# A change to a kernel

A Trainium2 kernel in raw Bass. Each change is traced through the code before it is run; then its result is given, and at the end why.

## The inputs

The reference program's inputs, by name, type and shape:

~~~text
L0_attn_x: float32 [16, 256, 256]
L0_attn_w_q: float32 [256, 256]
L0_attn_b_q: float32 [256]
L0_attn_w_k: float32 [256, 256]
L0_attn_b_k: float32 [256]
L0_attn_w_v: float32 [256, 256]
L0_attn_b_v: float32 [256]
L0_attn_w_g: float32 [256, 256]
L0_attn_b_g: float32 [256]
L0_attn_w_o: float32 [256, 256]
L0_attn_b_o: float32 [256]
L0_attn_gn_weight: float32 [256]
L0_attn_gn_bias: float32 [256]
L0_ffn_router_w: float32 [8, 256]
L0_ffn_gate_up_proj: float32 [8, 256, 1024]
L0_ffn_down_proj: float32 [8, 512, 256]
L0_ffn_shared_gate_w: float32 [256, 512]
L0_ffn_shared_up_w: float32 [256, 512]
L0_ffn_shared_down_w: float32 [512, 256]
~~~

## The kernel

This version passes the check below. Parts that the changes do not touch are left out, as marked.

~~~python
from contextlib import ExitStack
import numpy as np
import concourse.bass as bass
from concourse import mybir
F32 = mybir.dt.float32
F32R = mybir.dt.float32r
I32 = mybir.dt.int32
ALU = mybir.AluOpType
ACT = mybir.ActivationFunctionType
X = mybir.AxisListType.X
P = 128
SEQS, SEQ, D = 16, 256, 256
# ... lines 13 to 18 left out
NTILE = SEQS * SEQ // P
KT = D // P
EXPERTS, FF = 8, 512
FT = FF // P
SLOTS = NTILE + EXPERTS - 1
# ... lines 24 to 30 left out
LAST = SLOTS - 1
HALF_FF = FF // 2
PARTED = {3: (0, 1), 4: (2, 3), 5: (4, 5), 6: (6, 7)}
SEATS = (EXPERTS - 1) * TOKENS + SLOTS * P
SEAT = 3
EPS = 1e-5
# ... lines 37 to 39 left out
def build(nc, x, w_q, b_q, w_k, b_k, w_v, b_v, w_g, b_g, w_o, b_o, gn_w, gn_b, router_w,
          gate_up, down, sh_gate, sh_up, sh_down, x_t, rotation, squares, token_seats, free_seats, out):
    ctx = ExitStack()
    with ctx:
        def scratch(name, shape, dt=F32):
            return nc.dram_tensor(name, shape, dt, kind="Internal").ap()
        def f32(ap):
            return ap.bitcast(F32)
# ... lines 48 to 56 left out
        before = sb("before", [P, P], F32R)
        ones = sb("ones", [P, P], F32R)
        priority = sb("priority", [P, EXPERTS])
        slot_no = sb("slot_no", [P, SLOTS])
# ... lines 61 to 89 left out
        slot_e = sb("slot_e", [P, SLOTS])
        slot_ei = sb("slot_ei", [P, SLOTS], I32)
        slot_r = sb("slot_r", [P, SLOTS])
        slot_row = sb("slot_row", [P, SLOTS])
        slot_ri = sb("slot_ri", [P, SLOTS], I32)
        rest = sb("rest", [P, 2 * TOK - 2 * EARLY * (EXPERTS - 1) - 5 * SLOTS - 8 * EXPERTS])
# ... lines 96 to 112 left out
        seat = sb("seat", [P, SLOTS, SEAT], I32)
# ... lines 114 to 118 left out
        with places:
# ... lines 120 to 125 left out
            wqk = p_sb("wqk", [P, 2, 2, KT, D], F32R)
            wvg = p_sb("wvg", [P, 2, KT, 2 * D], F32R)
# ... lines 128 to 167 left out
        with ExitStack() as early:
            e_sb = tensors(early)
            with ExitStack() as raw:
                raw_qk = tensors(raw)("raw_qk", [P, 2, KT, D])
                raw_vg = tensors(raw)("raw_vg", [P, KT, 2 * D])
# ... lines 173 to 176 left out
        mv2 = sb("mv2", [P, 2, 2])
        ln2_e = sb("ln2_e", [P, 2])
# ... lines 179 to 194 left out
        def q_k_bank(t, s):
            if t == 0:
                return duo[3 - s // 2][:, s % 2, :]
            if t == 2:
                return duo[2 + s // 2][:, s % 2, :]
            return duo[3][:, s % 2, :]
# ... lines 201 to 207 left out
            return duo[0] if f == PAIRS - 2 else x1_duo(f)
        def xT_of(t):
            return x1T if t == 1 else xT
        def new(name):
            return ctx.enter_context(nc.semaphore(name))
        class sig:
            ident_in = new("ident_in")
            first_in = new("first_in")
            bias_in = new("bias_in")
            bias_g_in = new("bias_g_in")
            c_in = new("c_in")
            r_in = new("r_in")
            wq_in = new("wq_in")
            wk_in = new("wk_in")
            wv_in = new("wv_in")
            wg_in = new("wg_in")
            warm_ok = new("warm_ok")
            raw_in = new("raw_in")
# ... lines 226 to 232 stand in the diff
            xin = new("xin")
            xres_in = new("xres_in")
            xT_hi = new("xT_hi")
            xT_lo = new("xT_lo")
            qk_ps = new("qk_ps")
            prod_ok = new("prod_ok")
            turned_ok = new("turned_ok")
            swap_ok = new("swap_ok")
            v_ps = new("v_ps")
# ... lines 242 to 326 left out
            mv2_ok = new("mv2_ok")
            lne2_ok = new("lne2_ok")
            lnr2_ok = new("lnr2_ok")
# ... lines 330 to 345 left out
        def is_slot(s):
            return 0 <= s < SLOTS
# ... lines 348 to 355 left out
        def one(t):
            return slice(t, t + 1) if isinstance(t, int) else bass.ds(t, 1)
# ... lines 358 to 364 left out
        last_lo = dn_rest[:, (LAST - 2 + 2) % RESTS, 0:FF].rearrange("p (f n) -> p f n", f=FT)
        def last_gu(part):
            return duo[(LAST + part) % 2]
# ... lines 368 to 372 left out
        def _(sp):
# ... lines 374 to 386 left out
            sp.wait_ge(sig.xT_lo, KT)
            sp.wait_ge(sig.qk_ps, 1)
# ... lines 389 to 405 left out
            sp.dma_start(slot_no[:, :], squares[:, 4 * P + EXPERTS:4 * P + EXPERTS + SLOTS]).then_inc(sig.r_in, 16)
            o = 4 * P + EXPERTS + SLOTS
# ... lines 408 to 415 left out
            def step(t):
                if t and has(t + 1):
                    sp.wait_ge(sig.xT_lo, KT * (t + 1))
# ... lines 419 to 463 left out
            def down_parts_out(e):
                rows = slice(P * e, P * (e + 1))
# ... lines 466 to 500 left out
            for s in range(RESTS, SLOTS):
# ... lines 502 to 507 left out
                elif s >= 13 and ahead < SLOTS:
                    if ahead == EARLY:
                        sp.wait_ge(sig.plan_ok, 4)
                        sp.wait_ge(sig.scat, 16 * NTILE)
                    for _ in range(2):
                        if ahead < SLOTS:
                            seat_load(ahead)
                            ahead += 1
            for s in (SLOTS - 2, SLOTS - 1):
                landed(sp, s)
        @block.scalar
# ... lines 519 to 525 stand in the diff
            act.wait_ge(sig.zero_ok, 1)
            nc.scalar.activation(warm[:, :], minus_half[:, 0:1], ACT.Silu).then_inc(sig.warm_ok, 1)
            def x_hi(t):
                for k in range(KT):
                    act.wait_ge(sig.xin, 16 * (t + 1))
                    if t > 1:
                        act.wait_ge(sig.g_ps, KT * (t if t > 2 else t - 1))
# ... lines 533 to 540 stand in the diff
            act.wait_ge(sig.wg_in, 16)
            nc.scalar.activation(wvg[:, 0, :, D:2 * D], raw_vg[:, :, D:2 * D], ACT.Copy).then_inc(sig.w_hi, 1)
            def off_diagonal(a, j):
                act.wait_ge(sig.s_ps, 8 * a + j + 1)
                act.wait_ge(sig.av_ps, at(4 * a + j // 2 - 1))
                nc.scalar.activation(sims[:, j % 4, :, 1, :], sim_duo(a, j)[:, :, P:2 * P], ACT.Copy)\
                    .then_inc(sig.s_off, 1)
            def ret_copy(a, g):
                act.wait_ge(sig.av_ps, 4 * a + 2 * g + 2)
# ... lines 550 to 556 left out
            def x1_hi(f):
                for k in range(KT):
# ... lines 559 to 561 left out
                    if f == 0:
                        act.wait_ge(sig.g_ps, KT * 2)
                        act.wait_ge(sig.qk_ps, 4 * 2)
# ... lines 565 to 608 left out
            def expert_hi(e):
                act.wait_ge(sig.egu_in[e], 16)
                if e < 2:
                    act.wait_ge(sig.g_ps, KT * PAIRS)
                    act.wait_ge(sig.xT_lo, KT * PAIRS)
# ... lines 614 to 621 left out
                nc.scalar.activation(w_gu_hi[:, e, :, :], w_gu[:, e, :, :], ACT.Copy).then_inc(sig.ew_hi, 1)
            def down_top(e):
                act.wait_ge(sig.dn_raw_in, 16 * (e + 1))
                if e:
                    act.wait_ge(sig.dn_top_out, 16 * e)
                    act.wait_ge(sig.dn_low_ok, e)
                nc.scalar.activation(dn_top[:, :], dn_raw[:, :], ACT.Copy).then_inc(sig.dn_top_ok, 1)
            def later_weights_hi():
                act.wait_ge(sig.raw_in, 16 * 3)
# ... lines 631 to 638 stand in the diff
            for t in range(1, PAIRS + 2):
                a, f = t - 1, t - 2
                if has(a) and t != 2:
                    for j in range(6):
                        off_diagonal(a, j)
                        if t == 1 and j == 1:
                            later_weights_hi()
                    ret_copy(a, 0)
                    for j in range(6, 8):
# ... lines 648 to 701 left out
                if has(a) and t < PAIRS:
                    y_scaled(a)
                    if in_parts(a):
                        y_top(a)
                    if t == 3:
                        expert_hi(EXPERTS - 2)
                    if t in PARTED and len(PARTED[t]) > 1:
                        down_top(PARTED[t][1])
                    if t == 1:
# ... lines 711 to 718 stand in the diff
            for e in range(4):
                act.dma_start(f32(w_dn[:, e, :, :]).rearrange("p f d -> p (f d)"), dn_hi_d[P * e:P * (e + 1), :])\
                    .then_inc(sig.edn_in, 16)
            def rows_hi(s):
                if is_slot(s):
                    act.wait_ge(sig.xsT_ps, at(s + 1))
                    act.wait_ge(sig.eg_ps, at(2 * s))
                    nc.scalar.activation(xsT[:, 0, :, :], duo[3][:, 0, 0:D].rearrange("p (k n) -> p k n", k=KT),
                                         ACT.Copy).then_inc(sig.xsT_hi, 1)
            rows_hi(0)
            for s in range(LAST):
# ... lines 730 to 740 left out
            act.wait_ge(sig.eh_ok, LAST)
            for part in range(2):
                cols = slice(HALF_FF * part, HALF_FF * (part + 1))
                act.wait_ge(sig.eg_ps, 2 * LAST + 2 * part + 1)
                nc.scalar.activation(e_act[:, cols], last_gu(part)[:, 0, cols], ACT.Silu,
                                     scale=f32(seat[:, LAST, :])[:, 2:3]).then_inc(sig.e_act_ok, 1)
            for part in range(2):
                act.wait_ge(sig.ehT_ps, LAST + 1 + part)
                nc.scalar.activation(last_hi[:, 2 * part:2 * part + 2, :], last_turned(part), ACT.Copy)\
                    .then_inc(sig.ehT_ok, 1)
        @block.gpsimd
        def _(pool):
            nc.gpsimd.memset(minus_half[:, :], -0.5).then_inc(sig.zero_ok, 1)
            nc.gpsimd.memset(minus_one[:, :], -1.0).then_inc(sig.zero_ok, 1)
            nc.gpsimd.memset(inv_e[:, :], float(np.exp(-1.0))).then_inc(sig.zero_ok, 1)
            pool.wait_ge(sig.blank_ok, 1)
            pool.dma_start(xz_d[TOKENS:TOKENS + 1, :], y[0:1, 0:2, :].rearrange("p q d -> p (q d)"))\
                .then_inc(sig.zrow_out, 16)
# ... lines 759 to 768 stand in the diff
                nc.gpsimd.tensor_tensor(turned[:, g, :, :], turned[:, g, :, :], swapped[:, g, :, :], ALU.add)\
                    .then_inc(sig.turned_ok, 1)
            def second_x_lo():
                for k in range(KT):
                    pool.wait_ge(sig.xT_hi, KT + k + 1)
                    nc.gpsimd.tensor_tensor(xT_of(1)[:, 1, k, :], x_in[:, k, :], f32(xT_of(1)[:, 0, k, :]), ALU.subtract)\
                        .then_inc(sig.xT_lo, 1)
            def group_rstd(a):
                pool.wait_ge(sig.var_ok, 2 * a + 2)
                nc.gpsimd.tensor_scalar(var_e[:, :], var[:, :], EPS, None, ALU.add).then_inc(sig.eps_ok, 1)
                pool.wait_ge(sig.eps_ok, a + 1)
                pool.wait_ge(sig.rn_ok, 2 * a)
                for i in range(2):
                    half = slice(16 * i, 16 * i + 16)
                    nc.gpsimd.tensor_tensor(rstd[:, half], var_e[:, half], minus_half[:, half], ALU.pow)\
                        .then_inc(sig.rstd_ok, 1)
            def residual(a):
                pool.wait_ge(sig.c_in, 16 * 4)
                pool.wait_ge(sig.xres_in, 16 * (a + 1))
                nc.gpsimd.tensor_tensor(x_res[:, :, :], x_res[:, :, :], over(bias_o[:, :], TILES),
                                        ALU.add).then_inc(sig.xb_ok, 1)
            def norm_scales(f):
                pool.wait_ge(sig.mv_ok, TILES * (f + 1))
                nc.gpsimd.tensor_scalar(ln_e[:, :], mv[:, :, 1], EPS, None, ALU.add).then_inc(sig.lne_ok, 1)
# ... lines 793 to 800 left out
            def expert_rest(e, n):
                pool.wait_ge(sig.ew_hi, n)
                nc.gpsimd.tensor_tensor(w_gu[:, e, :, :].bitcast(F32R), w_gu[:, e, :, :], f32(w_gu_hi[:, e, :, :]),
                                        ALU.subtract).then_inc(sig.ew_lo2, 1)
            def shared_down_rest():
                pool.wait_ge(sig.wsd_hi, 1)
                nc.gpsimd.tensor_tensor(wsd_s[:, 1, :, :], wsd[:, :, :], f32(wsd_s[:, 0, :, :]), ALU.subtract)\
                    .then_inc(sig.wsd_lo, 1)
            def down_rest(e):
# ... lines 810 to 812 left out
                nc.gpsimd.tensor_tensor(dn_low[:, :], dn_raw[:, :], f32(dn_top[:, :]), ALU.subtract)\
                    .then_inc(sig.dn_low_ok, 1)
            def seat_scores(p):
# ... lines 816 to 823 left out
                nc.gpsimd.tensor_scalar(powed1[:, :], powed[:, :], 1.0, None, ALU.add).then_inc(sig.pow1_ok, 1)
# ... lines 825 to 876 left out
                known = xz_d[0:TOKENS - TOK, :] if s < EARLY else xz_d
                pool.indirect_dma_start(xz[:, s % ROWS, :], None, known,
                                        bass.IndirectOffsetOnAxis(ap=seat[:, s, 0:1], axis=0))\
                    .then_inc(sig.xz_in[s % ROWS], 16)
            def scatter(s):
                pool.wait_ge(sig.of_ok, s + 1)
                if s > 1:
                    landed(pool, s - 2)
                pool.indirect_dma_start(out, bass.IndirectOffsetOnAxis(ap=seat[:, s, 1:2], axis=0),
# ... lines 886 to 893 stand in the diff
                nc.gpsimd.tensor_tensor(ln2_r[:, b], ln2_e[:, b], minus_half[:, 0:1], ALU.pow)\
                    .then_inc(sig.lnr2_ok, 1)
            gather(0)
            gather(1)
            gather(2)
# ... lines 899 to 909 stand in the diff
                if s == 7:
                    for i in range(TURNS):
                        pool.wait_ge(sig.seat_in[i], 16 * len(range(i, EARLY, TURNS)))
                if 0 <= s - 7 < TILES:
                    seat_scatter(PAIRS - 1, s - 7)
        @block.vector
        def _(dve):
            def x_lo(t):
                for k in range(KT):
                    dve.wait_ge(sig.xT_hi, KT * t + k + 1)
                    nc.vector.tensor_tensor(xT_of(t)[:, 1, k, :], x_in[:, k, :], f32(xT_of(t)[:, 0, k, :]), ALU.subtract)\
                        .then_inc(sig.xT_lo, 1)
            def products(t, s):
                side, g = s % 2, s // 2
                dve.wait_ge(sig.qk_ps, 4 * t + ((1, 3, 2, 4)[s] if t == 0 else s + 1))
                if has(t - 1):
                    dve.wait_ge(sig.s_ps, 8 * (t - 1) + 4 * (g + 1))
                if t == 0:
                    dve.wait_ge(sig.rot_in[s], 16)
                for f, to in enumerate((turned, cross)):
                    last = nc.vector.scalar_tensor_tensor(
                        out=to[:, g, side, :].rearrange("p (b n) -> p b n", b=2),
                        in0=q_k_bank(t, s).rearrange("p (b n) -> p b n", b=2),
                        scalar=bias_qk[:, side, g:g + 1],
                        in1=over(rot[:, 4 * side + 2 * g + f, :], 2), op0=ALU.add, op1=ALU.mult)
                last.then_inc(sig.prod_ok, 1)
            def swap(t, g):
                dve.wait_ge(sig.prod_ok, 4 * t + 2 * g + 2)
                dve.wait_ge(sig.turned_ok, at(2 * (t - 1) + g + 1))
                nc.vector.stream_shuffle(swapped[:, g, :, :], cross[:, g, :, :],
                                         [(i + HALF) % HD for i in range(HD)]).then_inc(sig.swap_ok, 1)
# ... lines 941 to 947 left out
            def v_biased(t):
                for i in range(2):
                    dve.wait_ge(sig.v_ps, 2 * t + i + 1)
                    dve.wait_ge(sig.av_ps, 4 * t)
                    nc.vector.tensor_tensor(v[:, 2 * i:2 * i + 2, :], duo[0][:, i, :].rearrange("p (q n) -> p q n", q=2),
                                            over(bias_v[:, :], 2), ALU.add).then_inc(sig.v_ok, 1)
            def x1_lo(f):
                for k in range(KT):
                    dve.wait_ge(sig.x1T_hi, KT * f + k + 1)
                    nc.vector.tensor_tensor(x1T[:, 1, k, :], x1T_duo(f)[:, k, :], f32(x1T[:, 0, k, :]), ALU.subtract)\
                        .then_inc(sig.x1T_lo, 1)
            def variance(a):
                for i in range(2):
                    dve.wait_ge(sig.sq_ok, 2 * a + i + 1)
                    dve.wait_ge(sig.eps_ok, a)
                    nc.vector.tensor_reduce(var[:, 16 * i:16 * i + 16],
                                            retT[:, i, :].rearrange("p (h d) -> p h d", d=HD), X, ALU.add)\
# ... lines 965 to 982 left out
            def y_rest(a):
                for k in range(KT):
                    dve.wait_ge(sig.yT_top, KT * (a - 1) + k + 1)
                    nc.vector.tensor_tensor(yT_lo[:, k, :], yT[:, k, :], f32(yT_hi[:, k, :]), ALU.subtract)\
# ... lines 987 to 994 left out
            def h_low(f, j):
                if h_parts(f):
                    dve.wait_ge(sig.h_top, FT * f + j + 1)
                    nc.vector.tensor_tensor(hT_lo(j), s_act[:, j % 2, :], f32(hT_hi[:, j, :]), ALU.subtract)\
                        .then_inc(sig.h_rest, 1)
            def shared_sum(p, i):
# ... lines 1001 to 1003 left out
                nc.vector.tensor_tensor(
                    zs[:, 2 * i:2 * i + 2, :], duo[2][:, i, :].rearrange("p (q n) -> p q n", q=2),
                    x1_of(p)[:, 2 * i:2 * i + 2, :], ALU.add)\
                    .then_inc(sig.zs_ok, 1)
            def output_sum(a, halves=range(2)):
                for i in halves:
                    dve.wait_ge(sig.o_ps, 2 * a + i + 1)
                    dve.wait_ge(sig.xb_ok, a + 1)
                    nc.vector.tensor_tensor(
                        x_res[:, 2 * i:2 * i + 2, :], duo[3][:, i, :].rearrange("p (q n) -> p q n", q=2),
                        x_res[:, 2 * i:2 * i + 2, :], ALU.add)\
# ... lines 1015 to 1024 left out
            def expert_lo(e, n):
                dve.wait_ge(sig.ew_hi, n)
                nc.vector.tensor_tensor(w_gu[:, e, :, :].bitcast(F32R), w_gu[:, e, :, :], f32(w_gu_hi[:, e, :, :]),
                                        ALU.subtract).then_inc(sig.ew_lo, 1)
            def shared_weights_lo():
                dve.wait_ge(sig.w_hi, 5)
                nc.vector.tensor_tensor(wsgu[:, :, 1, :, :], raw_gu[:, :, :, :], f32(wsgu[:, :, 0, :, :]), ALU.subtract)\
                    .then_inc(sig.w_lo, 1)
            def later_weights_lo():
                dve.wait_ge(sig.w_hi, 7)
                nc.vector.tensor_tensor(wr[:, :, 1, :], raw_r[:, :, :], f32(wr[:, :, 0, :]), ALU.subtract)\
                    .then_inc(sig.w_lo, 1)
                nc.vector.tensor_tensor(wo_s[:, 1, :, :], wo[:, :, :], f32(wo_s[:, 0, :, :]), ALU.subtract)\
                    .then_inc(sig.w_lo, 1)
# ... lines 1039 to 1046 left out
            def counted(first_, add):
                nc.vector.tensor_tensor(count[:, :], start[:, TILES, :], region[:, :], ALU.subtract).then_inc(sig.plan, 1)
                dve.wait_ge(sig.plan, first_ + 1)
                nc.vector.tensor_scalar(count_up[:, :], count[:, :], float(add), None, ALU.add).then_inc(sig.plan, 1)
# ... lines 1051 to 1056 left out
            def plan_early():
# ... lines 1058 to 1060 left out
                nc.vector.tensor_tensor_scan(early_end[:, :], slots_f[:, :], zero[:, :], 0.0, ALU.add, ALU.add)\
                    .then_inc(sig.plan, 1)
                nc.vector.tensor_scalar(skip[:, :], slots_f[:, :], -float(P), float(TOKENS), ALU.mult, ALU.add)\
# ... lines 1064 to 1070 left out
                nc.vector.tensor_reduce(slot_e[:, 0:EARLY], passed[:, :, :], X, ALU.add).then_inc(sig.plan, 1)
                dve.wait_ge(sig.plan, 9)
                nc.vector.tensor_reduce(slot_r[:, 0:EARLY], skipped[:, :, :], X, ALU.add).then_inc(sig.plan, 1)
                dve.wait_ge(sig.plan, 11)
                nc.vector.scalar_tensor_tensor(out=slot_row[:, 0:EARLY], in0=slot_no[:, 0:EARLY], scalar=float(P),
                                               in1=slot_r[:, 0:EARLY], op0=ALU.mult, op1=ALU.add).then_inc(sig.plan, 1)
# ... lines 1077 to 1079 left out
            def plan_counts():
# ... lines 1081 to 1085 left out
                nc.vector.tensor_tensor(early_n[:, 1:EXPERTS], early_end[:, 1:EXPERTS], early_end[:, 0:EXPERTS - 1],
                                        ALU.subtract).then_inc(sig.plan, 1)
                dve.wait_ge(sig.plan, 19)
                nc.vector.tensor_tensor(count[:, :], slots_f[:, :], early_n[:, :], ALU.subtract).then_inc(sig.plan, 1)
                nc.vector.tensor_tensor(skip[:, 0:EXPERTS - 1], early_n[:, 1:EXPERTS], slots_f[:, 0:EXPERTS - 1],
                                        ALU.subtract).then_inc(sig.plan, 1)
                dve.wait_ge(sig.plan, 21)
                nc.vector.tensor_tensor_scan(slot_end[:, :], count[:, :], zero[:, :], 0.0, ALU.add, ALU.add)\
                    .then_inc(sig.plan, 1)
            def plan_late():
                late = SLOTS - EARLY
# ... lines 1097 to 1099 left out
                nc.vector.tensor_scalar(skip[:, 0:EXPERTS - 1], skip[:, 0:EXPERTS - 1], float(P), float(TOKENS),
                                        ALU.mult, ALU.add).then_inc(sig.plan, 1)
# ... lines 1102 to 1104 left out
                nc.vector.tensor_reduce(slot_e[:, EARLY:SLOTS], passed[:, 0:late, :], X, ALU.add).then_inc(sig.plan, 1)
                nc.vector.tensor_scalar(slot_row[:, EARLY:SLOTS], slot_no[:, 0:late], early_n[:, 0:1], float(P),
                                        ALU.add, ALU.mult).then_inc(sig.plan, 1)
                dve.wait_ge(sig.plan, 25)
                nc.vector.tensor_reduce(slot_r[:, EARLY:SLOTS], skipped[:, 0:late, :], X, ALU.add).then_inc(sig.plan, 1)
                dve.wait_ge(sig.plan, 28)
                nc.vector.tensor_copy(slot_ei[:, EARLY:SLOTS], slot_e[:, EARLY:SLOTS]).then_inc(sig.plan_ok, 1)
                nc.vector.tensor_tensor(slot_row[:, EARLY:SLOTS], slot_row[:, EARLY:SLOTS], slot_r[:, EARLY:SLOTS], ALU.add)\
                    .then_inc(sig.plan, 1)
                dve.wait_ge(sig.plan, 29)
                nc.vector.tensor_copy(slot_ri[:, EARLY:SLOTS], slot_row[:, EARLY:SLOTS]).then_inc(sig.plan_ok, 1)
            def choose(p):
# ... lines 1117 to 1119 left out
                nc.vector.tensor_reduce(logits[:, :, :], parts.rearrange("p q h e -> p q e h"), X, ALU.add)\
# ... lines 1121 to 1138 left out
            def find_seats(p):
# ... lines 1140 to 1142 left out
                for q in range(TILES):
                    dve.wait_ge(sig.route, at(ROUTE * p + 6 + q))
                    nc.vector.tensor_tensor(start[:, q + 1, :], start[:, q, :], totals[:, q, :], ALU.add)\
                        .then_inc(sig.route, 1)
                dve.wait_ge(sig.route, at(ROUTE * p + 10))
                nc.vector.tensor_tensor(spot[:, :, :], ranks, start[:, 0:TILES, :], ALU.add).then_inc(sig.route, 1)
# ... lines 1149 to 1152 left out
                nc.vector.tensor_reduce(place[:, :], spot[:, :, :], X, ALU.add).then_inc(sig.route, 1)
# ... lines 1154 to 1158 left out
            dve.wait_ge(sig.w_hi, 1)
            nc.vector.tensor_tensor(wqk[:, 0, 1, :, :], raw_qk[:, 0, :, :], f32(wqk[:, 0, 0, :, :]),
                                    ALU.subtract).then_inc(sig.w_lo, 1)
            def rest_of_vg(n, cols):
                dve.wait_ge(sig.w_hi, n)
                nc.vector.tensor_tensor(wvg[:, 1, :, cols], raw_vg[:, :, cols], f32(wvg[:, 0, :, cols]), ALU.subtract)\
                    .then_inc(sig.w_lo, 1)
            dve.wait_ge(sig.first_in, 16 * 2)
            products(0, 0)
            dve.wait_ge(sig.wv_in, 16)
            dve.wait_ge(sig.bias_in, 16)
            v_heads = raw_vg[:, :, 0:D].rearrange("p k (h d) -> p k h d", d=HD)
            b_heads = bias_v[:, :].rearrange("p (h d) -> p h d", d=HD)
            nc.vector.tensor_reduce(mean_v[:, :, :], v_heads, X, ALU.add).then_inc(sig.center, 1)
            nc.vector.tensor_reduce(mean_b[:, :], b_heads, X, ALU.add).then_inc(sig.center, 1)
            dve.wait_ge(sig.center, 2)
            for k in range(KT):
                nc.vector.scalar_tensor_tensor(out=v_heads[:, k], in0=each(mean_v[:, k, :], HD), scalar=-1.0 / HD,
# ... lines 1177 to 1186 stand in the diff
            swap(0, 1)
            dve.wait_ge(sig.ident_in, 16 * 2)
            for t in range(1, PAIRS + 2):
                a, f = t - 1, t - 2
                if t == 2:
                    products(t, 0)
                    products(t, 1)
                elif has(a):
                    masked(a, 0)
# ... lines 1196 to 1203 left out
                    if has(t):
                        products(t, 0)
# ... lines 1206 to 1208 left out
                    if has(t):
                        products(t, 1)
                    masked(a, 3)
                if has(t):
                    products(t, 2)
                    products(t, 3)
                    swap(t, 0)
                    swap(t, 1)
# ... lines 1217 to 1294 left out
            def rows_lo(s):
                if is_slot(s):
                    dve.wait_ge(sig.xsT_hi, at(s + 1))
                    nc.vector.tensor_tensor(xsT[:, 1, :, :], duo[3][:, 0, 0:D].rearrange("p (k n) -> p k n", k=KT),
                                            f32(xsT[:, 0, :, :]), ALU.subtract).then_inc(sig.xsT_lo, 1)
# ... lines 1300 to 1306 left out
            def hidden_lo(s):
# ... lines 1308 to 1310 left out
                nc.vector.tensor_tensor(ehT_lo[:, :, :], duo[2][:, 0, :].rearrange("p (f n) -> p f n", f=FT),
                                        f32(ehT[:, :, :]), ALU.subtract).then_inc(sig.ehT_low_ok, 1)
            def slot_sum(s):
# ... lines 1314 to 1317 left out
                down_out = duo[3][:, 0, 0:D] if s == LAST else duo[2][:, 1, 0:D]
                nc.vector.tensor_tensor(of[:, s % OUTS, :], down_out, xz[:, s % ROWS, D:2 * D], ALU.add)\
# ... lines 1320 to 1323 left out
                nc.vector.bn_aggr(mv2[:, s % 2, :], st2[:, s % 2, :]).then_inc(sig.mv2_ok, 1)
            def last_act(part):
                cols = slice(HALF_FF * part, HALF_FF * (part + 1))
                dve.wait_ge(sig.eg_ps, 2 * LAST + 2 * part + 2)
                dve.wait_ge(sig.e_act_ok, LAST + 1 + part)
                dve.wait_ge(sig.ehT_ps, LAST)
                nc.vector.scalar_tensor_tensor(out=eh[:, cols], in0=last_gu(part)[:, 1, cols],
                                               scalar=f32(seat[:, LAST, :])[:, 2:3], in1=e_act[:, cols],
                                               op0=ALU.mult, op1=ALU.mult).then_inc(sig.eh_ok, 1)
            def last_hidden_lo(part):
                dve.wait_ge(sig.ehT_ok, LAST + 1 + part)
                dve.wait_ge(sig.ed_ps, LAST - 1)
# ... lines 1336 to 1341 stand in the diff
                nc.vector.tensor_scalar(of[:, s % OUTS, :], of[:, s % OUTS, :], mv2[:, s % 2, 0:1],
                                        ln2_r[:, s % 2:s % 2 + 1], ALU.subtract, ALU.mult).then_inc(sig.of_ok, 1)
            rows_lo(0)
            shared_sum(PAIRS - 1, 1)
            for s in range(SLOTS + 2):
                if s < LAST:
                    slot_act(s)
                    rows_lo(s + 1)
                if s == LAST - 1:
                    slot_norm(s - 2)
                if s == LAST:
                    last_act(0)
# ... lines 1354 to 1366 stand in the diff
                    go_on(PAIRS - 1)
                if s == 4:
                    find_seats(PAIRS - 1)
                if s == 6:
                    plan_counts()
                if s == 7:
                    plan_late()
        @block.tensor
        def _(pe):
            mm = nc.tensor.matmul
            def three(out_, left, right, kt, start=True, stop=True):
                for k in range(kt):
                    for n, (a, b) in enumerate(PASSES):
                        last = mm(out_, left(a, k), right(b, k), start=start and k == 0 and n == 0,
                                  stop=stop and k == kt - 1 and n == len(PASSES) - 1)
                return last
            def project(t, s):
                side, g = s % 2, s // 2
                if t == 0 and s == 0:
                    pe.wait_ge(sig.xin, 16)
                    pe.wait_ge(sig.wq_in, 16)
                    for k in range(KT):
                        last = mm(q_k_bank(t, s), raw_qk[:, 0, k, P * g:P * (g + 1)], x_in[:, k, :],
                                  start=k == 0, stop=k == KT - 1)
                    last.then_inc(sig.qk_ps, 1)
                    return
                if t == 0:
                    pe.wait_ge(sig.xT_hi, KT)
                    pe.wait_ge(sig.w_hi, side + 1)
                    for n, (a, b) in enumerate(PASSES):
                        if n == 1:
                            pe.wait_ge(sig.xT_lo, KT)
                        if n == 2:
                            if side:
                                pe.wait_ge(sig.wk_lo, 1)
                            else:
                                pe.wait_ge(sig.w_lo, 1)
                        for k in range(KT):
                            last = mm(q_k_bank(t, s), wqk[:, side, a, k, P * g:P * (g + 1)], xT_of(t)[:, b, k, :],
# ... lines 1406 to 1412 stand in the diff
                        pe.wait_ge(sig.z_ok, s - 1)
                elif s < 2:
                    pe.wait_ge(sig.prod_ok, 4 * (t - 1) + 2)
                    pe.wait_ge(sig.z_ok, at(2 * (t - 2) + s + 1))
                    if t == 1:
# ... lines 1418 to 1423 stand in the diff
                b, g = quad % 2, quad // 2
                pe.wait_ge(sig.turned_ok, 2 * a + g + 1)
                if quad == 0:
                    pe.wait_ge(sig.v_ok, 2 * (a + 1))
                    if a > 1:
                        pe.wait_ge(sig.gate_ok, KT * (a + 1))
                    pe.wait_ge(sig.h_ok, at(FT * (a - 1)))
                if quad == 1 and a == PAIRS - 1:
                    pe.wait_ge(sig.z_ok, 2 * a)
                for kb in range(2):
                    key = SEQ * b + P * kb
                    for i in range(4):
# ... lines 1436 to 1438 left out
                        rows = slice(HD * i, HD * (i + 1))
                        last = mm(sim_duo(a, j)[:, i % 2, SEQ * kb:SEQ * kb + SEQ - P * kb],
# ... lines 1441 to 1444 left out
            def values(a, n):
# ... lines 1446 to 1454 left out
                for kb in range(2):
                    for i in range(4):
# ... lines 1457 to 1459 left out
                        last = mm(duo[2][HD * i:HD * (i + 1), g, lo:SEQ * (b + 1)],
# ... lines 1461 to 1464 left out
            def first_v():
                def passes(q, chosen):
                    for n in chosen:
                        a, b = PASSES[n]
                        for k in range(KT):
                            last = mm(duo[0][:, q // 2, D * (q % 2):D * (q % 2 + 1)], xT[:, a, k, q * P:(q + 1) * P],
                                      wvg[:, b, k, 0:D], start=n + k == 0, stop=n == 1 and k == KT - 1)
                    return last
                pe.wait_ge(sig.w_hi, 3)
                passes(0, (0, 2))
                passes(2, (0, 2))
                pe.wait_ge(sig.w_lo, 2)
# ... lines 1477 to 1479 left out
            def v_project(t):
                if t == 0:
                    first_v()
                    return
                pe.wait_ge(sig.xT_lo, KT * (t + 1))
                pe.wait_ge(sig.s_diag, 8 * t)
                for q in range(TILES):
                    last = three(duo[0][:, q // 2, D * (q % 2):D * (q % 2 + 1)],
                                 lambda part, k: xT_of(t)[:, part, k, q * P:(q + 1) * P],
                                 lambda part, k: wvg[:, part, k, 0:D], KT)
                    if q % 2:
# ... lines 1491 to 1497 stand in the diff
                        pe.wait_ge(sig.retT_ok, 2)
                        pe.wait_ge(sig.gate_ok, KT + n)
                    three(gate_bank(t, n), lambda part, k: wvg[:, part, k, D + P * n:D + P * (n + 1)],
                          lambda part, k: xT_of(t)[:, part, k, :], KT).then_inc(sig.g_ps, 1)
            def ret_transposes(a):
                pe.wait_ge(sig.ident_in, 16 * 2)
                pe.wait_ge(sig.retT_ok, 2 * (a + 1))
                pe.wait_ge(sig.s_diag, 8 * (a + 1))
                if has(a + 1):
# ... lines 1507 to 1529 left out
                        for k in range(KT):
                            last = turn_tile(k, q)
                            if q == TILES - 1:
                                last.then_inc(sig.x1T_ps, 1)
                else:
                    for k in range(KT):
                        for q in range(TILES):
                            last = turn_tile(k, q)
                        last.then_inc(sig.x1T_ps, 1)
# ... lines 1539 to 1545 stand in the diff
                        last = mm(x1_duo(f)[0:2 * EXPERTS, 0, :], wr[:, k, :, :].rearrange("p h e -> p (h e)"),
                                  x1T[:, part, k, :], start=k + part == 0, stop=k + part == KT)
                last.then_inc(sig.lgT_ps, 1)
            def gate_up_shared(f, j, i):
                if i == 0:
                    if j < 2:
                        if has(f + 2):
                            if j == 0:
                                pe.wait_ge(sig.v_ok, 2 * (f + 3))
# ... lines 1555 to 1570 left out
            def rank(f):
# ... lines 1572 to 1576 left out
                mm(x1_duo(f)[:, 1, 2 * w:3 * w], before[:, :], flat, start=True, stop=True)
                mm(x1_duo(f)[:, 1, 3 * w:4 * w], ones[:, :], flat, start=True, stop=True).then_inc(sig.rank_ps, 1)
# ... lines 1579 to 1584 left out
            def slot_transposes(s):
                if is_slot(s):
# ... lines 1587 to 1593 left out
            def shared_down(f, half):
                def down_part(q, parts):
                    if h_parts(f):
                        for n in parts:
                            for m, (a, b) in enumerate(PASSES):
                                left = hT_lo(n) if a else hT_hi[:, n, :]
                                last = mm(duo[2][:, q // 2, D * (q % 2):D * (q % 2 + 1)], left[:, q * P:(q + 1) * P],
                                          wsd_s[:, b, n, :], start=n + m == 0, stop=n == FT - 1 and m == len(PASSES) - 1)
                        return last
                    for n in parts:
                        last = mm(duo[2][:, q // 2, D * (q % 2):D * (q % 2 + 1)], hT[:, n, q * P:(q + 1) * P],
# ... lines 1605 to 1618 left out
                    down_part(1, range(FT)).then_inc(sig.dn_ps, 1)
                else:
                    down_part(2, [FT - 1])
                    if f == PAIRS - 1:
                        slot_transposes(0)
                    down_part(3, range(FT)).then_inc(sig.dn_ps, 1)
            def output(a):
                pe.wait_ge(sig.c_in, 16 * 4)
                pe.wait_ge(sig.yT_ok, KT * (a + 1))
# ... lines 1628 to 1634 stand in the diff
                        last = three(duo[3][:, q // 2, D * (q % 2):D * (q % 2 + 1)],
                                     lambda part, k: halves[part][:, k, q * P:(q + 1) * P],
                                     lambda part, k: wo_s[:, part, k, :], KT)
                    else:
                        for k in range(KT):
                            last = mm(duo[3][:, q // 2, D * (q % 2):D * (q % 2 + 1)], yT[:, k, q * P:(q + 1) * P],
                                      wo[:, k, :], start=(k == 0), stop=(k == KT - 1))
                    if q % 2:
                        last.then_inc(sig.o_ps, 1)
# ... lines 1644 to 1648 left out
            for n in range(BLANKS):
                mm(duo[0][:, 0, 0:D], blank[:, 0:P], blank[:, 0:D], start=True, stop=True)
# ... lines 1651 to 1731 left out
            def slot_down(s, e):
# ... lines 1733 to 1738 left out
                for f in range(FT):
                    weights = (dn_flat[:, bass.ds(e * (FT * D) + f * D, D)],
                               dn_rest[:, (s + 2) % RESTS, f * D:(f + 1) * D])
                    for n, (left, right) in enumerate(PASSES):
                        last = mm(duo[2][:, 1, 0:D], halves[left][:, f, :], weights[right],
# ... lines 1744 to 1752 left out
            def last_gate_up(e):
                pe.wait_ge(sig.xsT_lo, LAST + 1)
                for part in range(2):
                    pe.wait_ge(sig.eh_ok, LAST - 1 + part)
                    cols = slice(HALF_FF * part, HALF_FF * (part + 1))
                    for half in range(2):
                        three(last_gu(part)[:, half, cols], lambda n, k: xsT[:, n, k, :],
# ... lines 1760 to 1762 left out
            def last_hidden(part):
                pe.wait_ge(sig.eh_ok, LAST + 1 + part)
                if part:
                    pe.wait_ge(sig.place_ok, PAIRS)
                else:
                    pe.wait_ge(sig.ehT_low_ok, LAST)
# ... lines 1769 to 1772 left out
            def last_down(e):
                pe.wait_ge(sig.rest_in[LAST % RESTS], 16 * (LAST // RESTS + 1))
                def passed(f, n):
                    left, right = PASSES[n]
                    weights = (dn_flat[:, bass.ds(e * (FT * D) + f * D, D)],
                               dn_rest[:, (LAST + 2) % RESTS, f * D:(f + 1) * D])
                    return mm(duo[3][:, 0, 0:D], (last_hi, last_lo)[left][:, f, :], weights[right],
                              start=f + n == 0, stop=f == FT - 1 and n == len(PASSES) - 1)
                pe.wait_ge(sig.ehT_low_ok, LAST + 1)
# ... lines 1782 to 1784 left out
                pe.wait_ge(sig.ehT_ok, LAST + 2)
# ... lines 1786 to 1788 left out
                pe.wait_ge(sig.ehT_low_ok, LAST + 2)
# ... lines 1790 to 1795 left out
            for s in range(SLOTS):
                last_e, this_e = this_e, first_e if s == 0 else next_e
                if s < LAST:
# ... lines 1799 to 1801 left out
                if s == LAST:
                    last_gate_up(this_e)
                    last_hidden(0)
                if 0 <= s - 1 < LAST:
                    slot_down(s - 1, last_e)
                if s < LAST:
                    slot_hidden(s)
                if s == LAST:
# ... lines 1810 to 1813 left out
def tables():
# ... lines 1815 to 1823 left out
    for group in range(2):
        heads = decay[4 * group:4 * group + 4, None]
        for e in range(2):
            for i, table in enumerate((np.cos(angle), np.sin(angle) * (1 - 2 * e))):
# ... lines 1828 to 1830 left out
    squares = np.zeros((P, 4 * P + EXPERTS + SLOTS + EXPERTS), f)
# ... lines 1832 to 1836 left out
    squares[:, 4 * P + EXPERTS:4 * P + EXPERTS + SLOTS] = np.arange(SLOTS)
    squares[:, 4 * P + EXPERTS + SLOTS:] = TOKENS * np.arange(EXPERTS)
# ... lines 1839 to 1877 left out
~~~

## The check

Each version is built for the chip and then run in the instruction-level simulator with its race detector on. The run must end, and the outputs must be finite and agree with the reference within bounds. A version can fail by a data race, a semaphore race, a deadlock, NaN or inf, wrong values, a read of memory that it has not written, or a refusal by the build. The simulator fills memory that was never written with NaN and refuses most reads of bytes that still belong to an earlier tile. The race detector takes semaphore waits and drains, with what follows from them, as order. Queue order serves between TensorE's matmuls and transposes, except in the row-tile case below; on another engine it does not order a compute instruction's write after an earlier compute instruction's read, whatever the distance. It also counts as data races, when nothing orders them, two engines on one PSUM bank and 32-partition quadrant, reads included; two matmuls from different row tiles of one tiling mode into one bank and quadrant; and two Pool instructions in which different Q7 cores both read or both write the same 16 partitions, the cores being counted from each operand's start partition. A wait on an engine's compute instruction covers its earlier compute instructions. Most reads of SBUF or PSUM bytes last written under another tensor's name are refused, padding included.

## Change 1, to the kernel above

~~~diff
--- before.py
+++ after.py
@@ -226,7 +226,6 @@
             w_hi = new("w_hi")
             w_lo = new("w_lo")
             wk_lo = new("wk_lo")
-            wg_lo = new("wg_lo")
             center = new("center")
             blank_ok = new("blank_ok")
             rot_in = [new(f"rot_in{i}") for i in range(4)]
@@ -519,7 +518,9 @@
         def _(act):
             def k_rows(w):
                 return w.rearrange("(k p) n -> p k n", p=P)
-            act.dma_start(raw_qk[:, 0, :, :], k_rows(w_q)).then_inc(sig.wq_in, 16)
+            for g in range(2):
+                cols = slice(P * g, P * (g + 1))
+                act.dma_start(raw_qk[:, 0, :, cols], k_rows(w_q)[:, :, cols]).then_inc(sig.wq_in, 16)
             act.dma_start(raw_qk[:, 1, :, :], k_rows(w_k)).then_inc(sig.wk_in, 16)
             act.dma_start(raw_vg[:, :, 0:D], k_rows(w_v)).then_inc(sig.wv_in, 16)
             act.dma_start(raw_vg[:, :, D:2 * D], k_rows(w_g)).then_inc(sig.wg_in, 16)
@@ -533,8 +534,11 @@
                         act.wait_ge(sig.qk_ps, 4 * (t if t > 2 else t - 1))
                     nc.scalar.activation(xT_of(t)[:, 0, k, :], x_in[:, k, :], ACT.Copy).then_inc(sig.xT_hi, 1)
             x_hi(0)
-            for side, landed_ in enumerate((sig.wq_in, sig.wk_in)):
-                act.wait_ge(landed_, 16)
+            for side in range(2):
+                if side:
+                    act.wait_ge(sig.wk_in, 16)
+                else:
+                    act.wait_ge(sig.wq_in, 16 * 2)
                 nc.scalar.activation(wqk[:, side, 0, :, :], raw_qk[:, side, :, :], ACT.Copy).then_inc(sig.w_hi, 1)
             act.wait_ge(sig.center, 4)
             nc.scalar.activation(wvg[:, 0, :, 0:D], raw_vg[:, :, 0:D], ACT.Copy).then_inc(sig.w_hi, 1)
@@ -631,8 +635,8 @@
                 nc.scalar.activation(wsgu[:, :, 0, :, :], raw_gu[:, :, :, :], ACT.Copy).then_inc(sig.w_hi, 1)
                 nc.scalar.activation(wr[:, :, 0, :], raw_r[:, :, :], ACT.Copy).then_inc(sig.w_hi, 1)
                 act.wait_ge(sig.c_in, 16 * 4)
-                act.wait_ge(sig.w_lo, 2)
-                act.wait_ge(sig.wg_lo, 1)
+                act.wait_ge(sig.w_lo, 3)
+                act.wait_ge(sig.wk_lo, 1)
                 nc.scalar.activation(wo_s[:, 0, :, :], wo[:, :, :], ACT.Copy).then_inc(sig.w_hi, 1)
             x_hi(1)
             gate_act(0)
@@ -711,8 +715,8 @@
                         act.wait_ge(sig.r_in, 16 * N_IN)
                         for n, exact in enumerate((before, ones)):
                             nc.scalar.activation(exact[:, :], x1[:, 0, n * P:(n + 1) * P], ACT.Copy).then_inc(sig.counts_ok, 1)
-                        act.wait_ge(sig.w_lo, 2)
-                        act.wait_ge(sig.wg_lo, 1)
+                        act.wait_ge(sig.w_lo, 3)
+                        act.wait_ge(sig.wk_lo, 1)
                         nc.scalar.activation(wsd_s[:, 0, :, :], wsd[:, :, :], ACT.Copy).then_inc(sig.wsd_hi, 1)
             act.wait_ge(sig.gu_ps, 2 * FT * PAIRS)
             act.wait_ge(sig.dn_top_out, 16 * EXPERTS)
@@ -759,10 +763,6 @@
             pool.wait_ge(sig.w_hi, 2)
             nc.gpsimd.tensor_tensor(wqk[:, 1, 1, :, :], raw_qk[:, 1, :, :], f32(wqk[:, 1, 0, :, :]), ALU.subtract)\
                 .then_inc(sig.wk_lo, 1)
-            pool.wait_ge(sig.w_hi, 4)
-            pool.wait_ge(sig.w_lo, 2)
-            nc.gpsimd.tensor_tensor(wvg[:, 1, :, D:2 * D], raw_vg[:, :, D:2 * D], f32(wvg[:, 0, :, D:2 * D]), ALU.subtract)\
-                .then_inc(sig.wg_lo, 1)
             def turn(t, g):
                 pool.wait_ge(sig.swap_ok, 2 * t + g + 1)
                 pool.wait_ge(sig.prod_ok, 4 * t + 2 * g + 2)
@@ -886,8 +886,9 @@
                                         of[:, s % OUTS, :], None).then_inc(sig.out_done[s % 2], 16)
             def slot_rstd(s):
                 b = slice(s % 2, s % 2 + 1)
-                pool.wait_ge(sig.mv2_ok, s + 1)
-                nc.gpsimd.tensor_scalar(ln2_e[:, b], mv2[:, s % 2, 1:2], EPS, None, ALU.add).then_inc(sig.lne2_ok, 1)
+                if s < LAST:
+                    pool.wait_ge(sig.mv2_ok, s + 1)
+                    nc.gpsimd.tensor_scalar(ln2_e[:, b], mv2[:, s % 2, 1:2], EPS, None, ALU.add).then_inc(sig.lne2_ok, 1)
                 pool.wait_ge(sig.lne2_ok, s + 1)
                 if s > 1:
                     pool.wait_ge(sig.of_ok, s - 1)
@@ -899,11 +900,9 @@
             for s in range(SLOTS + 2):
                 if is_slot(s + 3):
                     gather(s + 3)
-                if s == SLOTS:
-                    slot_rstd(s - 1)
                 if is_slot(s - 2):
                     scatter(s - 2)
-                if is_slot(s - 1) and s < SLOTS:
+                if is_slot(s - 1):
                     slot_rstd(s - 1)
                 if s == 4:
                     seat_scores(PAIRS - 1)
@@ -1177,10 +1176,11 @@
                                                in1=v_heads[:, k], op0=ALU.mult, op1=ALU.add).then_inc(sig.center, 1)
             products(0, 1)
             rest_of_vg(3, slice(0, D))
-            products(0, 2)
-            swap(0, 0)
             nc.vector.scalar_tensor_tensor(out=b_heads, in0=each(mean_b[:, :], HD), scalar=-1.0 / HD,
                                            in1=b_heads, op0=ALU.mult, op1=ALU.add).then_inc(sig.center, 1)
+            swap(0, 0)
+            rest_of_vg(4, slice(D, 2 * D))
+            products(0, 2)
             dve.wait_ge(sig.center, 5)
             v_biased(0)
             products(0, 3)
@@ -1336,6 +1336,11 @@
                 nc.vector.tensor_tensor(last_lo[:, 2 * part:2 * part + 2, :], last_turned(part),
                                         f32(last_hi[:, 2 * part:2 * part + 2, :]), ALU.subtract)\
                     .then_inc(sig.ehT_low_ok, 1)
+            def last_eps():
+                dve.wait_ge(sig.mv2_ok, SLOTS)
+                dve.wait_ge(sig.lnr2_ok, LAST - 1)
+                nc.vector.tensor_scalar(ln2_e[:, LAST % 2:LAST % 2 + 1], mv2[:, LAST % 2, 1:2], EPS, None, ALU.add)\
+                    .then_inc(sig.lne2_ok, 1)
             def slot_norm(s):
                 dve.wait_ge(sig.mv2_ok, s + 1)
                 dve.wait_ge(sig.lnr2_ok, s + 1)
@@ -1354,13 +1359,17 @@
                     last_act(1)
                     last_hidden_lo(0)
                     slot_norm(s - 2)
+                if s == SLOTS:
+                    slot_norm(s - 2)
                 if is_slot(s - 1):
                     slot_sum(s - 1)
+                if s == SLOTS:
+                    last_eps()
                 if s < LAST:
                     hidden_lo(s)
                 if s == LAST:
                     last_hidden_lo(1)
-                if is_slot(s - 2) and s not in (LAST - 1, LAST):
+                if is_slot(s - 2) and s not in (LAST - 1, LAST, SLOTS):
                     slot_norm(s - 2)
                 if s == 2:
                     choose(PAIRS - 1)
@@ -1406,7 +1415,11 @@
                                       start=n + k == 0, stop=n == len(PASSES) - 1 and k == KT - 1)
                     last.then_inc(sig.qk_ps, 1)
                     return
-                pe.wait_ge(sig.xT_lo, KT * (t + 1))
+                early_high = t == 1 and s == 0
+                if early_high:
+                    pe.wait_ge(sig.xT_hi, KT * 2)
+                else:
+                    pe.wait_ge(sig.xT_lo, KT * (t + 1))
                 if t == 2:
                     pe.wait_ge(sig.retT_ok, 2 * t)
                     if s > 1:
@@ -1418,6 +1431,15 @@
                         pe.wait_ge(sig.gate_ok, s + 1)
                 else:
                     pe.wait_ge(sig.prod_ok, 4 * t + s - 1)
+                if early_high:
+                    for n, (a, b) in enumerate(((0, 0), (1, 0), (0, 1))):
+                        for k in range(KT):
+                            if b:
+                                pe.wait_ge(sig.xT_lo, KT + k + 1)
+                            last = mm(q_k_bank(t, s), wqk[:, side, a, k, P * g:P * (g + 1)], xT_of(t)[:, b, k, :],
+                                      start=n + k == 0, stop=n == 2 and k == KT - 1)
+                    last.then_inc(sig.qk_ps, 1)
+                    return
                 three(q_k_bank(t, s), lambda part, k: wqk[:, side, part, k, P * g:P * (g + 1)],
                       lambda part, k: xT_of(t)[:, part, k, :], KT).then_inc(sig.qk_ps, 1)
             def similarities(a, quad):
@@ -1491,7 +1513,7 @@
                         last.then_inc(sig.v_ps, 1)
             def gate_project(t, parts=range(KT)):
                 if t == 0:
-                    pe.wait_ge(sig.wg_lo, 1)
+                    pe.wait_ge(sig.w_lo, 3)
                     pe.wait_ge(sig.prod_ok, 2)
                 for n in parts:
                     if t == 1:
@@ -1539,7 +1561,7 @@
             def router(f):
                 pe.wait_ge(sig.x1T_lo, KT * (f + 1))
                 if f == 0:
-                    pe.wait_ge(sig.w_lo, 4)
+                    pe.wait_ge(sig.w_lo, 5)
                     pe.wait_ge(sig.r_in, 16 * N_IN)
                 for k in range(KT):
                     for part in range(2):
@@ -1628,7 +1650,7 @@
                 if in_parts(a):
                     pe.wait_ge(sig.yT_rest, KT * a)
                     if a == 1:
-                        pe.wait_ge(sig.w_lo, 5)
+                        pe.wait_ge(sig.w_lo, 6)
                 for q in range(TILES):
                     if in_parts(a):
                         halves = (yT_hi, yT_lo)
~~~

### Trace

1. The hunks in order:
   - `wg_lo` is dropped.
   - The w_q load into `raw_qk[:, 0]` becomes two DMAs by column half, each adding 16 to `wq_in`.
   - ACT's waits become `wq_in` 32 for side 0 and `wk_in` 16 for side 1.
   - The waits before `wo_s` and `wsd_s` become `w_lo` 3 and `wk_lo` 1.
   - Pool's `wvg` gate remainder is removed.
   - Pool's `slot_rstd` skips `ln2_e` for LAST, and the loop calls it after `scatter`.
   - DVE reorders `products(0, 2)`, `swap(0, 0)` and the `b_heads` operation, and gains `rest_of_vg(4, ...)`.
   - `last_eps` is added, and `slot_norm` moves at s == SLOTS.
   - PE project(1, 0) gets an early-high path.
   - `gate_project`, `router` and `output` wait for new `w_lo` counts.

2. `wg_lo`: every printed use (two ACT waits, the Pool increment, the `gate_project` wait) is replaced or removed in the diff. No printed use is left.

3. The w_q load. The scalar queue issues `act.dma_start(raw_qk[:, 0, :, cols], ...)` for g = 0 (columns 0..127) and g = 1 (columns 128..255), with no wait between them. Both add 16 to `wq_in`, whose final value is 32. Shapes agree: [128, 2, 128] on both sides, in runs of 512 bytes.
   - ACT's reader waits for `16 * 2`, the total, so both halves have landed there.
   - PE's reader is unchanged. In `project`, t == 0 and s == 0: `pe.wait_ge(sig.xin, 16)`, `pe.wait_ge(sig.wq_in, 16)`, then matmuls read `raw_qk[:, 0, k, P * g:P * (g + 1)]` with g = 0, the columns of the first DMA.

4. Does 16 on `wq_in` mean the first DMA has landed? The Trainium skill's DMA page says that a DMA's 16 is made of increments from engines that finish independently, that completion is not FIFO per issuing engine, and that two DMAs in flight on one semaphore can fill the count with the later one's early completions. Here 10 increments from g = 0 and 6 from g = 1 also make 16, with columns 0..127 incomplete. Before the change the only increment was one DMA's 16, so the wait had one meaning.

5. Could another line order the two? `xin` covers the x load, not w_q. Nothing printed on ACT waits between the two issues, and PE waits for nothing from `w_hi` in this branch; that wait is in the t == 0 branch after the return. The scalar queue issues the two in order, but does not put all of the first DMA's increments before the second's. So a wait for 16 can be met by different increments, and the read of raw_qk behind it is not ordered with the first load. This stands as a finding.

6. `w_lo` recount, all increments on DVE: 1 for q, 2 for `rest_of_vg(3)`, 3 for `rest_of_vg(4)`, 4 for `shared_weights_lo`, then 5 (wr) and 6 (wo_s) from `later_weights_lo`. Gate waits for 3, router for 5, output for 6, and `first_v` for 2: each matches its producer. The remainder is a legal VectorE subtract over SBUF, with the same operands that Pool used.

7. Waits lost with the Pool block: `w_hi` 4 and `w_lo` 2. `w_hi` 4 moves into `rest_of_vg(4, ...)`. The next printed Pool work, `turn`, waits for `swap_ok` and `prod_ok`. The old `wg_lo` wait also covered Pool's earlier k remainder; the added `wk_lo` 1 on ACT now supplies that cover before `wo_s` and `wsd_s` are written.

8. DVE start order: can it hang? `rest_of_vg(3)` needs ACT's third `w_hi`, which needs `center` 4, produced by the two `v_heads` operations before it. `rest_of_vg(4)` needs the next ACT copy, gated by `wg_in`. `swap(0, 0)` needs `prod_ok` 2, from products (0,0) and (0,1). `products(0, 2)` needs `qk_ps` 2, and PE's printed waits there do not depend on the moved DVE work. `b_heads` still makes `center` 5 before `v_biased(0)`. No cycle.

9. Early-high project(1, 0): `q_k_bank(1, 0)` is `duo[3][:, 0, :]`, read by products (0,0) and last by ACT's `gate_act(0)` for k = 0. The retained `prod_ok` 2 covers products (0,0), and the retained `gate_ok` 1 covers that last reader. High operands wait for `xT_hi` 4. The low passes wait for `xT_lo` 3 for k = 0 and 4 for k = 1, which `second_x_lo` increments in that order. Can Pool's increments be confused with the t = 0 pair? Pool starts after `xT_hi` 3, from `x_hi(1)`, which ACT issues after its earlier work. The call to `x_lo(0)` is in left-out lines, so its exact place is unseen; nothing printed shows a mix. The start flag is on n + k == 0, the stop on n == 2 and k == 1: one six-matmul group.

10. The tail on DVE at s = SLOTS: `slot_norm(LAST - 1)`, then `slot_sum(LAST)`, then `last_eps`; at SLOTS + 1 comes `slot_norm(LAST)`. The exclusion tuple stops a double call. `last_eps` waits for `mv2_ok` SLOTS, its own `bn_aggr`, and for `lnr2_ok` LAST - 1, which covers Pool's previous read of that `ln2_e` parity (slot LAST - 2).

11. `lne2_ok` now has two producers. Can DVE's increment satisfy Pool's wait for slot LAST - 1? `slot_norm(LAST - 1)` first waits for `lnr2_ok` LAST, so Pool has already passed its wait for `lne2_ok` LAST. Then only DVE's increment makes SLOTS for the final wait. Ordered.

12. Pool at s = SLOTS: `scatter(LAST - 1)` waits for `of_ok` LAST, which comes from `slot_norm(LAST - 1)`, whose `lnr2_ok` came from Pool's previous trip. `slot_rstd(LAST)` follows once, since `is_slot(s - 1)` is false at SLOTS + 1. No circular wait.

13. Weighing. The remainder recount, the tail and the early-high path close on printed lines. The split w_q load does not: `pe.wait_ge(sig.wq_in, 16)` sits between two concurrent producers of a semaphore that reaches 32. This is structural, on any schedule, and comes at the first projection. The unordered read of raw_qk is the consequence, so a data-race report is the alternative; the ambiguous wait itself is the more direct fault. The forecast is a semaphore race.

Verdict before the run: it fails with a semaphore race (chance of passing: 10 in 100).

### Result

The version failed with a semaphore race.

~~~text
SemaphoreRace: PE (I-6000) waits for semaphore $106 wq_in >= 16, which can be met by Activation (I-1442) (incremented it to 16) and also by Activation (I-1443) (incremented it to 32): on hardware the wait may pass after either.
~~~

## Trying a fix

Steps 4 and 5 found it: PE's wait for `wq_in` >= 16 is the message's wait, I-1442 and I-1443 are the two halves' DMAs. The repair gives the second half its own semaphore; PE's wait then counts only the half it reads, and ACT waits for both.

~~~diff
--- before.py
+++ after.py
@@ -219,4 +219,5 @@
             r_in = new("r_in")
             wq_in = new("wq_in")
+            wq_rest_in = new("wq_rest_in")
             wk_in = new("wk_in")
             wv_in = new("wv_in")
@@ -519,7 +520,7 @@
             def k_rows(w):
                 return w.rearrange("(k p) n -> p k n", p=P)
-            for g in range(2):
+            for g, half_in in enumerate((sig.wq_in, sig.wq_rest_in)):
                 cols = slice(P * g, P * (g + 1))
-                act.dma_start(raw_qk[:, 0, :, cols], k_rows(w_q)[:, :, cols]).then_inc(sig.wq_in, 16)
+                act.dma_start(raw_qk[:, 0, :, cols], k_rows(w_q)[:, :, cols]).then_inc(half_in, 16)
             act.dma_start(raw_qk[:, 1, :, :], k_rows(w_k)).then_inc(sig.wk_in, 16)
             act.dma_start(raw_vg[:, :, 0:D], k_rows(w_v)).then_inc(sig.wv_in, 16)
@@ -539,5 +540,6 @@
                     act.wait_ge(sig.wk_in, 16)
                 else:
-                    act.wait_ge(sig.wq_in, 16 * 2)
+                    act.wait_ge(sig.wq_in, 16)
+                    act.wait_ge(sig.wq_rest_in, 16)
                 nc.scalar.activation(wqk[:, side, 0, :, :], raw_qk[:, side, :, :], ACT.Copy).then_inc(sig.w_hi, 1)
             act.wait_ge(sig.center, 4)
~~~

Each semaphore now has one DMA and a final value of 16, so PE's wait can be met only by columns 0..127, and ACT's copy still follows both halves. The added semaphore takes the place of the dropped `wg_lo`, so the number of names is that of the passing kernel. The remaining risk is a fault that the early stop hid, in the `w_lo` recount, the early-high projection or the tail; the printed orders there close, so a pass is likely. Chance of passing: 83 in 100.

The patched version passed the check.

The run bears out the cause and the forecast. The patch cures the fault: each wait now counts one load, and PE still starts on the first half alone. It gives up nothing of the change and costs one more semaphore. Raising PE's wait to `16 * 2` would also mend it, but would lose that early start. The pass tests the other hunks only together, and the patched version was not run on a chip.

## Why change 1 failed

The rule is in the Trainium skill's DMA page: two DMAs in flight need a semaphore each where a wait counts only one of them, because the later one's engine completions can fill the earlier one's count. A wait for the total of both, as ACT's was, is safe on one semaphore. In the kernel before the change one DMA was the only printed producer of `wq_in`, so 16 meant that it had landed.

A chip can be harmed as well. The skill page reports stale reads on trn2 from this pattern in one test program. This kernel was not run on a chip.

The trace in hindsight. The forecast was right. Steps 4 and 5 decided it, and they hold.

The result settles the choice in step 13 between a data-race and a semaphore-race report. The patched version keeps the recounted `w_lo` values, the tail and the early-high path. Its pass therefore agrees with steps 6 to 12 as far as the check goes.

Step 9 rested partly on left-out lines, as it said, for the place of the `x_lo(0)` call. For PE, step 8 used only the printed waits.

To carry over. When one DMA is split into several on the same semaphore, recheck every wait that kept the old count: a wait below the new total does not tell which piece landed unless the other pieces' increments are ordered after that wait or after the increments that it counts. Issue order on the queue is no such order. Give each piece that is awaited on its own its own semaphore, or issue the later piece only after the earlier one has landed.
